# A change to a kernel

A Trainium2 kernel in raw Bass. Each change is traced through the code before it is run; then its result is given, and at the end why.

## The inputs

From the reference program:

~~~python
kernel_name = 'mk_gnn_ffn_d1_gnn_r8_1ae234'
~~~

The reference program's inputs, by name, type and shape:

~~~text
x: float32 [6250, 512]
src: int32 [100000]
dst: int32 [100000]
edge_attr_8: float32 [100000, 8]
L0_gnn_Wq: float32 [512, 512]
L0_gnn_bq: float32 [512]
L0_gnn_Wk: float32 [512, 512]
L0_gnn_bk: float32 [512]
L0_gnn_Wv: float32 [512, 512]
L0_gnn_bv: float32 [512]
L0_gnn_Wo: float32 [512, 512]
L0_gnn_bo: float32 [512]
L0_ffn_Wa: float32 [3, 160, 160]
L0_ffn_ba: float32 [3, 160]
L0_ffn_Ws: float32 [3, 160, 160]
L0_ffn_bs: float32 [3, 160]
~~~

## The kernel

This version passes the check below. Parts that the changes do not touch are left out, as marked.

~~~python
import concourse.bass as bass
from concourse import mybir
from contextlib import ExitStack
class Queue:
    def __init__(self, eng):
        self.eng, self.reached = eng, {}
    def wait_ge(self, sem, value):
        if value > self.reached.get(sem.name, 0):
            self.eng.wait_ge(sem, value)
            self.reached[sem.name] = value
def build(nc, x, src, dst, attr, wq, bq, wk, bk, wv, bv, wo, bo, waT, ba, wsT, bs, out):
    f32, i32 = mybir.dt.float32, mybir.dt.int32
    bf16, u16 = mybir.dt.bfloat16, mybir.dt.uint16
    ALU, ACT, AX = mybir.AluOpType, mybir.ActivationFunctionType, mybir.AxisListType
    N, E, D = 6250, 100000, 512
    W = 49
    TS = 782
    T = 832
    NB = T // 16
    NH = T // 8
    REC = 10
    YW = 520
    BIG = 1.0e30
    rows_of = [min(128, N - 128 * w) for w in range(W)]
    FULL = 127 * TS
# ... lines 26 to 32 stand in the diff
    ctx = ExitStack()
    with ctx:
        def sb(name, shape, dt):
            return ctx.enter_context(nc.sbuf_tensor(name, shape, dt))
        def dram(name, shape, dt):
            return nc.dram_tensor(name, shape, dt, kind="Internal").ap()
        def sem(name):
            return ctx.enter_context(nc.semaphore(name))
        def sems(name, n):
            return [sem(f"{name}{i}") for i in range(n)]
        Qd = dram("q_scratch", (W * 128, D), f32)
        Kd = dram("k_scratch", (N, D), f32)
        Vd = dram("v_scratch", (N, YW), f32)
        recd = dram("rec_scratch", (128 * T, REC), f32)
        loTd = dram("lo_rows", (TS * 128,), bf16)
        srcTd = dram("src_rows", (TS * 128,), u16)
# ... lines 49 to 52 left out
        R1 = sb("R1", [128, W * YW], f32)
        R2 = sb("R2", [128, T * REC], f32)
        R3 = sb("R3", [128, TS * REC], f32)
        rowR = sb("rowR", [128, 2, 2048], bf16)
        ident = sb("ident", [128, 128], f32)
        iotaF = sb("iotaF", [128, 128], f32)
# ... lines 59 to 67 left out
        one1 = sb("one1", [128, 1], f32)
        PS = ctx.enter_context(nc.psum_tensor("banks", [128, 8 * 512], f32))
        BK = [PS[:, 512 * i:512 * i + 512] for i in range(8)]
        def carve(base, start=0):
            at = [start]
            def take(n, dt=f32):
                words = n if dt in (f32, i32) else (n + 1) // 2
                v = base[:, at[0]:at[0] + words]
                at[0] += words
                assert at[0] <= base.shape[1], (base.name, at[0])
                return v if dt == f32 else v.bitcast(dt)
            return take
        def bcast_last(ap, n, m):
            return ap.rearrange("p (t a) -> p t a", a=1).broadcast_to([128, n, m])
        a = carve(R1)
        iotaI = a(128).bitcast(i32)
        pI = a(1).bitcast(i32)
        a(3)
        low = a(128)
        upp = a(128)
        onesf = a(128)
        W3 = [a(2048).rearrange("p (c n) -> p c n", c=4) for _ in range(3)]
        Bs = a(1536, bf16)
        ar = carve(R2)
        Bt = [ar(3 * 48, bf16).rearrange("p (r n) -> p r n", r=3) for _ in range(2)]
        Bf = [ar(48) for _ in range(2)]
        Br = [ar(48) for _ in range(2)]
        srcI = a(TS).bitcast(i32)
        dstI = a(TS).bitcast(i32)
        tI = a(TS).bitcast(i32)
        srcF = a(TS)
        hiF = a(TS)
        inv = a(TS)
        nlo0 = loS[:, 0:TS]
        rec = R3[:, :].rearrange("p (t r) -> p t r", r=REC)
        defT = rowR[:, 1, 1024:1024 + 64 * REC].bitcast(f32)
        at8 = R2[:, 0:TS * 8]
# ... lines 105 to 110 stand in the diff
        W1a = f_(192)
        W1s = f_(192)
        W1b = f_(320)
        W2t = f_(12)
# ... lines 115 to 123 stand in the diff
        GB = a2(8 * W).rearrange("p (t n) -> p t n", n=W)
        rank = a2(2 * 8).rearrange("p (a t) -> p a t", a=2)
        psel = a2(2 * 8).rearrange("p (a t) -> p a t", a=2)
        sm = [a2(8) for _ in range(6)]
        ridx = small[:, 64:96].bitcast(i32).rearrange("p (a t) -> p a t", a=4)
        scr = [a2(128) for _ in range(2)]
        xin = [ar(512) for _ in range(3)]
        xT = [a2(512).rearrange("p (c n) -> p c n", c=4) for _ in range(2)]
        stg = [a2(512), a2(512), a2(YW)]
        stV = stg[2].rearrange("p (h d) -> p h d", d=65)
        rowsS = [ar(1024, u16) for _ in range(3)]
        rowsL = [rowR[:, i // 2, 1024 * (i % 2):1024 * (i % 2) + 1024] for i in range(4)]
        st6 = small[:, 0:12].rearrange("p (a n) -> p a n", a=2)
# ... lines 137 to 149 left out
        GK = (1, 2, 6)
        s_iota = sem("s_iota")
        s_cv = sem("s_cv")
# ... lines 153 to 155 left out
        s_edge = sem("s_edge")
        s_bias = sem("s_bias")
        s_tr, s_trv, s_rows = sem("s_tr"), sem("s_trv"), sem("s_rows")
        s_fwz, s_fw = sem("s_fwz"), sem("s_fw")
        s_bl, s_bv, s_brow = sem("s_bl"), sem("s_bv"), sem("s_brow")
        s_hv, s_habs, s_ha, s_hp, s_hist = sem("s_hv"), sem("s_habs"), sem("s_ha"), sem("s_hp"), sem("s_hist")
        s_x = sems("s_xin", 3)
        s_ln, s_lnq, s_lnd = sem("s_ln"), sem("s_lnq"), sem("s_lnd")
        s_pt, s_xT, s_pj, s_stv = sem("s_pt"), sem("s_xT"), sem("s_pj"), sem("s_stv")
        s_st = sems("s_st", 3)
        s_htot, s_hcopy = sem("s_htot"), sem("s_hcopy")
        s_wid, s_widr = sem("s_wid"), sem("s_widr")
        s_rl, s_rs = sems("s_rl", 4), sems("s_rs", 3)
        s_ab, s_sh, s_at = sem("s_ab"), sem("s_sh"), sem("s_at")
# ... lines 170 to 179 stand in the diff
            unit_s[c, 0] = first
            first += 1
            if c % 8 < 7:
                unit_s[c, 1] = first
                first += 1
        assert first >= UNITS
        sc_at = [16 * sum(chn[i] for i in range(c % 4, c + 1, 4)) for c in range(NCH)]
        rank_at = [sum(chn[:c + 1]) for c in range(NCH)]
        def pv_unit(u):
            return divmod(u, 4)
        Qall = R1[:, 0:W * 512].rearrange("p (w n) -> p w n", n=512)
        L = R3[:, 0:T * 8].rearrange("p (b t h) -> p b t h", h=8, t=16)
        recS = R2[:, :].rearrange("p (b t r) -> p b t r", t=16, r=REC)
        recT = R2[:, :].rearrange("p (t r) -> p t r", r=REC)
        cw = carve(small, 1792)
        Wp = [cw(320, bf16) for _ in range(3)]
        Wr = cw(320)
        sel = [cw(36, bf16).rearrange("p (i j f) -> p i j f", i=3, j=3) for _ in range(3)]
# ... lines 198 to 209 left out
        b = carve(R2)
        KR = 16
        Kr = [b(1024) for _ in range(KR // 2)]
        ohT = [small[:, 1024 * i:1024 * i + 1024].rearrange("p (t n) -> p t n", n=128) for i in range(2)]
        c5 = carve(R3, T * 8)
        Lr = [c5(128).rearrange("p (t h) -> p t h", h=8) for _ in range(2)]
        ZB = c5(2 * 180).rearrange("p (k n) -> p k n", k=2)
        sfr = [c5(130, bf16) for _ in range(2)]
# ... lines 218 to 229 left out
        b7 = carve(R2)
        VR = 16
        s_v2 = s_k + sems("s_v2", VR - KR // 2)
        v_base = [16 * T // (KR // 2) if i < KR // 2 else 0 for i in range(VR)]
        Vr = [b7(YW) for _ in range(VR)]
        ohTb = [small[:, 2048 + 512 * i:2560 + 512 * i].bitcast(bf16).rearrange("p (t n) -> p t n", n=128) for i in range(2)]
        EZ = c5(248)
        Yall = R1[:, :].rearrange("p (w n) -> p w n", n=YW)
        YB = [PS[:, 0:1024], PS[:, 1024:2048], PS[:, 2048:3072]]
# ... lines 239 to 248 left out
        d = carve(R2)
        e_ = carve(R3)
# ... lines 251 to 253 left out
        xr = [d(512) for _ in range(XR)]
        yn = [d(512) for _ in range(2)]
        yT = [d_(512).rearrange("p (c n) -> p c n", c=4) for d_ in (d, d, e_, e_)]
        xn = [e_(512) for _ in range(4)]
        h1 = [e_(512) for _ in range(3)]
        h2 = [e_(512) for _ in range(3)]
        FT = e_(512, bf16)
        sc = [e_(192) for _ in range(SR)]
        yd = [e_(16) for _ in range(2)]
# ... lines 263 to 278 left out
        def _(e):
            q = Queue(e)
            q.wait_ge(s_z, 1)
            for p0, p1 in ((0, 112), (112, 127)):
                e.dma_start(srcI[p0:p1, :], src[p0 * TS:p1 * TS].rearrange("(p t) -> p t", t=TS)).then_inc(s_src, 16)
            e.dma_start(srcI[127:128, 0:TAIL], src[FULL:E].rearrange("(p t) -> p t", p=1)).then_inc(s_src, 16)
            q.wait_ge(s_z, 2)
            for p0, p1 in ((0, 112), (112, 127)):
                e.dma_start(dstI[p0:p1, :], dst[p0 * TS:p1 * TS].rearrange("(p t) -> p t", t=TS)).then_inc(s_dst, 16)
            e.dma_start(dstI[127:128, 0:TAIL], dst[FULL:E].rearrange("(p t) -> p t", p=1)).then_inc(s_dst, 16)
            q.wait_ge(s_iota, 3)
            for p0, p1 in ((0, 112), (112, 127)):
                e.dma_start(at8[p0:p1, :], attr[p0 * TS:p1 * TS, :].rearrange("(p t) h -> p (t h)", t=TS)).then_inc(s_attr, 16)
            e.dma_start(at8[127:128, 0:TAIL * 8], attr[FULL:E, :].rearrange("(p t) h -> p (t h)", p=1)).then_inc(s_attr, 16)
            for n, w_ in enumerate((wq, wk, wv)):
                e.dma_start(W3[n], w_.rearrange("(c p) n -> p c n", p=128)).then_inc(s_wqkv, 16)
            q.wait_ge(s_trv, 14)
            for st, dd in ((stl, loTd), (stu, srcTd)):
                e.dma_start(dd[0:768 * 128].rearrange("(c p n) -> p c n", p=128, n=128), st[:, 0:6, :]).then_inc(s_rows, 16)
                e.dma_start(dd[768 * 128:TS * 128].rearrange("(p n) -> p n", n=128), st[0:14, 6, :]).then_inc(s_rows, 16)
# ... lines 299 to 302 left out
            def unit(u):
# ... lines 304 to 314 left out
                if m == 2:
                    q.wait_ge(s_cv, 10)
# ... lines 317 to 320 left out
            for i, b_ in enumerate((bq, bk, bv)):
# ... lines 322 to 324 left out
            e.dma_start(recd.rearrange("(p a n) r -> p a (n r)", p=128, n=32),
                        defT.rearrange("p (a n) -> p a n", a=1).broadcast_to([128, T // 32, 32 * REC])).then_inc(s_def, 16)
# ... lines 327 to 329 left out
            for pi_, (wT, bb) in enumerate(((waT, ba), (wsT, bs))):
                for k_, r_ in enumerate((0, 1, 35, 36)):
                    wload(W0[k_:k_ + 1, 128 * pi_:128 * pi_ + 128], wT[0, r_:r_ + 1, 0:128])
                    wload(W0[k_:k_ + 1, 256 + 32 * pi_:288 + 32 * pi_], wT[0, r_:r_ + 1, 128:160])
# ... lines 334 to 343 left out
                wload(b2r[:, 2 * pi_:2 * pi_ + 2], bb[2:3, 100:102].broadcast_to([128, 2]))
# ... lines 345 to 352 left out
            for k_ in range(NCH):
                if k_ in unit_h:
                    unit(unit_h[k_])
# ... lines 356 to 358 left out
            e.dma_start(widr[:, :], widd[0:T].rearrange("(a t) -> a t", a=1).broadcast_to([8, T])).then_inc(s_widr, 16)
            def s_rows_of(c):
                n = chn[c]
# ... lines 362 to 364 left out
                e.dma_start(rowsL[c % 4][:, 0:128 * n], loTd[1024 * c:1024 * c + 128 * n]
                            .rearrange("(a n) -> a n", a=1).broadcast_to([128, 128 * n])).then_inc(s_rl[c % 4], 16)
                if c >= 3:
                    q.wait_ge(s_rank, rank_at[c - 3])
                e.dma_start(rowsS[c % 3][:, 0:128 * n], srcTd[1024 * c:1024 * c + 128 * n]
                            .rearrange("(a n) -> a n", a=1).broadcast_to([128, 128 * n])).then_inc(s_rs[c % 3], 16)
# ... lines 371 to 384 left out
            q.wait_ge(s_rank, TS)
            e.dma_start(R2[:, :], recd.rearrange("(p t) r -> p (t r)", p=128)).then_inc(s_rec, 16)
# ... lines 387 to 390 left out
            def rows2(b_):
                e.dma_start(rowR[:, b_ % 2, :], loSd[2048 * b_:2048 * b_ + 2048]
                            .rearrange("(a n) -> a n", a=1).broadcast_to([128, 2048])).then_inc(s_r[b_ % 2], 16)
            def flags(b_):
                e.dma_start(sfr[b_ % 2][:, 0:128], sfd[2048 * b_:2048 * b_ + 2048].rearrange("(t a n) -> t a n", a=1, n=128)
                            .broadcast_to([16, 8, 128])).then_inc(s_sf[b_ % 2], 16)
# ... lines 397 to 408 left out
            e.dma_start(tAB[0:8, :, :], endd.rearrange("(a k t) -> a k t", a=1, k=2)[:, :, 0:T].broadcast_to([8, 2, T])).then_inc(s_lfe, 16)
# ... lines 410 to 448 left out
            for w in pair(G - 1):
                f_store(w)
            for g in range(G - 4, G):
                q.wait_ge(s_out[g % 4], 32 * (g // 4) + 16 * len(pair(g)))
        @block.gpsimd
        def _(e):
            q = Queue(e)
            last_rec, last_node = e.alloc_register("last_rec"), e.alloc_register("last_node")
            e.reg_mov(last_rec, 128 * T - 1)
            e.reg_mov(last_node, N - 1)
            e.iota(iotaI, pattern=[[1, 128]], base=0, channel_multiplier=0).then_inc(s_iota, 1)
            e.iota(pI, pattern=[[0, 1]], base=0, channel_multiplier=1).then_inc(s_iota, 1)
            e.memset(R2[:, TAIL * 8:TS * 8], 0.0).then_inc(s_iota, 1)
# ... lines 462 to 475 stand in the diff
                q.wait_ge(s_def, 16)
                q.wait_ge(s_ridx, c + 1)
                for j in range(chn[c]):
                    e.indirect_dma_start(recd, bass.IndirectOffsetOnAxis(ap=ridx[:, c % 4, j:j + 1], axis=0), rec[:, 8 * c + j, :], None,
                                         bounds_check=last_rec, oob_is_err=False).then_inc(s_sc[c % 4], 16)
            q.wait_ge(s_loS, 2)
            q.wait_ge(s_L, 1)
            q.wait_ge(s_wb, 8)
            for i in range(3):
                q.wait_ge(s_st[i], 16 * W)
            q.wait_ge(s_pj, 3 * W)
            q.wait_ge(s_stv, 3 * W)
            for t in range(T):
# ... lines 489 to 493 left out
            e.memset(R1[:, 0:YP * YW], 0.0).then_inc(s_y0p, 1)
# ... lines 495 to 507 left out
        def _(e):
            q = Queue(e)
            def unit(u):
# ... lines 511 to 523 left out
                i = 3 * w + m
                bank = BK[4 + i % 2]
                to, of = stg[m][0:n, :], bank[0:n, :]
                if m == 2:
                    to, of = stV[0:n, :, 0:64], of.rearrange("p (h d) -> p h d", d=64)
                q.wait_ge(s_pj, i + 1)
                q.wait_ge(s_st[i % 3], 16 * (i // 3))
                e.activation(to, of, ACT.Copy, scale=0.125 if m == 0 else 1.0).then_inc(s_stv, 1)
            def ln_root(w):
                n, k = rows_of[w], w % 2
                q.wait_ge(s_ln, 3 * w + 3)
                e.activation(rs[0:n, k, 1:2], rs[0:n, k, 0:1], ACT.Sqrt).then_inc(s_lnq, 1)
            nabs = 0
            for c in range(NCH + AHEAD):
# ... lines 538 to 555 stand in the diff
                n = chn[c]
                q.wait_ge(s_rl[c % 4], 16 * (c // 4 + 1))
                q.wait_ge(s_sg, c - 2)
                e.activation(AT[c % 3][:, 0:n, :], rowsL[c % 4][:, 0:128 * n].rearrange("p (t n) -> p t n", n=128),
                             ACT.Abs, bias=npidx[:, 0:1]).then_inc(s_at, 1)
                q.wait_ge(s_at, 2 * c + 1)
                e.activation(AT[c % 3][:, 0:n, :], AT[c % 3][:, 0:n, :], ACT.Relu, bias=one1[:, 0:1], scale=-1.0).then_inc(s_at, 1)
            s_at_of(0)
            s_at_of(1)
            for c in range(NCH):
                if c + 2 < NCH:
                    s_at_of(c + 2)
                for k in range(2):
                    if (c, k) in unit_s:
# ... lines 570 to 572 left out
            q.wait_ge(s_rank, TS)
# ... lines 574 to 588 left out
            def one_hot_T(h_):
# ... lines 590 to 598 left out
                e.activation(ohT[h_ % 2], rowR[:, b_ % 2, 1024 * (h_ % 2):1024 * (h_ % 2) + 1024].rearrange("p (t n) -> p t n", n=128),
                             ACT.Abs, bias=npidx[:, 0:1]).then_inc(s_oh, 1)
                q.wait_ge(s_oh, 2 * h_ + 1)
                e.activation(ohT[h_ % 2], ohT[h_ % 2], ACT.Relu, bias=one1[:, 0:1], scale=-1.0).then_inc(s_oh, 1)
            def clear_some(i):
                zz = iotaF[:, 0:120].rearrange("p (a n) -> p a n", a=1).broadcast_to([128, 13, 120])
                w0 = YP + 3 * i
                q.wait_ge(s_q1, T)
                e.activation(R1[:, w0 * YW:(w0 + 3) * YW].rearrange("p (a n) -> p a n", n=120), zz, ACT.Copy, scale=0.0).then_inc(s_y0a, 1)
# ... lines 608 to 629 left out
            def p2_pva(t):
# ... lines 631 to 633 left out
                for h in range(HA2, 8):
                    ins = e.activation(heads(Vr[t % VR], h, h + 1), heads(Vr[t % VR], h, h + 1), ACT.Copy, scale=ph[:, h:h + 1])
                ins.then_inc(s_pva, 1)
# ... lines 637 to 653 left out
            def f_FT(g):
                FB = BK[3].bitcast(bf16)
                for i, w in enumerate(pair(g)):
# ... lines 657 to 662 left out
                    ins = e.copy(o, v)
                ins.then_inc(s_FT, 1)
            def f_h1r(g):
                C = 256 * len(pair(g))
                for k_, m_ in enumerate((128, 128, 64)):
                    q.wait_ge(s_h1, 3 * g + k_ + 1)
                    q.wait_ge(s_h2, 3 * g)
                    e.activation(h1[k_][0:m_, 0:C], BK[4 + k_][0:m_, 0:C], ACT.Relu, bias=b01[0:m_, k_:k_ + 1]).then_inc(s_h1r, 1)
            def f_h2r(g, k_):
                C = 256 * len(pair(g))
                m_ = 64 if k_ == 2 else 128
                q.wait_ge(s_h2, 3 * g + k_ + 1)
                q.wait_ge(s_h3, g)
                e.activation(h2[k_][0:m_, 0:C], BK[4 + k_][0:m_, 0:C], ACT.Relu, bias=b01[0:m_, 3 + k_:4 + k_]).then_inc(s_h2r, 1)
# ... lines 677 to 706 left out
        def _(e):
            q = Queue(e)
            nv = 0
            e.memset(srcI[:, TAIL:TS], 8191).then_inc(s_z, 1)
            e.memset(dstI[:, TAIL:TS], 0).then_inc(s_z, 1)
            q.wait_ge(s_iota, 1)
            e.tensor_copy(iotaF[:, :], iotaI).then_inc(s_cv, 1)
            q.wait_ge(s_iota, 2)
            e.tensor_copy(pidx[:, :], pI).then_inc(s_cv, 1)
            q.wait_ge(s_cv, 2)
            e.tensor_scalar(ident[:, :], iotaF[:, :], pidx[:, 0:1], None, ALU.is_equal).then_inc(s_cv, 1)
            e.tensor_scalar(low, iotaF[:, :], pidx[:, 0:1], None, ALU.is_lt).then_inc(s_cv, 1)
            e.tensor_scalar(upp, iotaF[:, :], pidx[:, 0:1], None, ALU.is_gt).then_inc(s_cv, 1)
            e.memset(onesf, 1.0).then_inc(s_cv, 1)
            e.memset(ones[:, :], 1.0).then_inc(s_cv, 1)
            e.tensor_scalar(npidx[:, :], pidx[:, 0:1], -1.0, None, ALU.mult).then_inc(s_cv, 1)
            e.memset(one1[:, :], 1.0).then_inc(s_cv, 1)
            for t_ in (W1a, W1s, W1b, W2t, b01, b2r):
                e.memset(t_, 0.0).then_inc(s_fwz, 1)
            q.wait_ge(s_src, 48)
            e.tensor_copy(srcF, srcI).then_inc(s_v, 1)
            e.tensor_scalar(tI, srcI, 7, None, ALU.logical_shift_right).then_inc(s_v, 1)
            nv += 2
            q.wait_ge(s_v, nv)
            e.tensor_copy(hiF, tI).then_inc(s_edge, 1)
            q.wait_ge(s_edge, 1)
            e.scalar_tensor_tensor(rec[:, :, 8:9].rearrange("p t a -> p (t a)"), hiF, -128.0, srcF, ALU.mult, ALU.add).then_inc(s_edge, 1)
# ... lines 734 to 739 stand in the diff
                n = min(128, TS - 128 * c)
                q.wait_ge(s_tr, 2 * c + 2)
                e.tensor_copy(stl[0:n, c, :], BK[c % 2][0:n, 0:128]).then_inc(s_trv, 1)
                e.tensor_copy(stu[0:n, c, :], BK[c % 2][0:n, 128:256]).then_inc(s_trv, 1)
            def ln_stats(w):
                n, xt, k = rows_of[w], xin[w % 3], w % 2
                q.wait_ge(s_x[w % 3], 16 * (w // 3 + 1))
                e.bn_stats(st6[0:n, k, :], xt[0:n, :]).then_inc(s_ln, 1)
                q.wait_ge(s_ln, 3 * w + 1)
                e.bn_aggr(mv[0:n, k, :], st6[0:n, k, :]).then_inc(s_ln, 1)
                q.wait_ge(s_ln, 3 * w + 2)
                e.tensor_scalar(rs[0:n, k, 0:1], mv[0:n, k, 1:2], 1e-5, None, ALU.add).then_inc(s_ln, 1)
            def ln_out(w):
# ... lines 753 to 758 left out
                e.tensor_scalar(xt[0:n, :], xt[0:n, :], mv[0:n, k, 0:1], rs[0:n, k, 0:1], ALU.subtract, ALU.mult).then_inc(s_lnd, 1)
            def unit(u):
                if u >= UNITS:
                    return
                w, part = pv_unit(u)
                if part == 0 and w + 1 < W:
                    ln_stats(w + 1)
                if part == 1 and w + 1 < W:
                    ln_out(w + 1)
            def split_bias(k, n, bf, br, bt):
                e.tensor_copy(bt[0:32, 0, 0:n], bf[0:32, 0:n]).then_inc(s_bv, 1)
                q.wait_ge(s_bv, 4 * k + 1)
                e.tensor_tensor(br[0:32, 0:n], bf[0:32, 0:n], bt[0:32, 0, 0:n], ALU.subtract).then_inc(s_bv, 1)
                q.wait_ge(s_bv, 4 * k + 2)
                e.tensor_copy(bt[0:32, 1, 0:n], br[0:32, 0:n]).then_inc(s_bv, 1)
# ... lines 774 to 792 stand in the diff
                    split_bias(0, 48, Bf[0], Br[0], Bt[0])
# ... lines 794 to 803 stand in the diff
            q.wait_ge(s_hist, NCH)
            e.tensor_copy(sHt, BK[0][:, 0:W]).then_inc(s_hcopy, 1)
            e.memset(z0, 0.0).then_inc(s_v, 1)
            nv += 1
            q.wait_ge(s_htot, 2)
            e.tensor_scalar(sC, BK[1][:, 64:64 + W], 127.0, None, ALU.add).then_inc(s_v, 1)
            nv += 1
            q.wait_ge(s_v, nv)
            e.tensor_copy(sTi, sC).then_inc(s_v, 1)
            nv += 1
            q.wait_ge(s_v, nv)
            e.tensor_scalar(sTi, sTi, 7, None, ALU.logical_shift_right).then_inc(s_v, 1)
            nv += 1
# ... lines 817 to 826 left out
            e.scalar_tensor_tensor(Cs[2][:, :, 8], sC, 128.0, BK[1][:, 0:W], ALU.mult, ALU.add).then_inc(s_hcopy, 1)
# ... lines 828 to 837 left out
            e.tensor_tensor(wC, sInc.rearrange("p (a n) -> p a n", a=1).broadcast_to([128, 7, W]),
                            bcast_last(wF, 7, W), ALU.is_le).then_inc(s_v, 1)
# ... lines 840 to 845 left out
            def s_ab_of(c):
                q.wait_ge(s_sh, c - NR + 1)
                q.wait_ge(s_psel, c - NR + 1)
                build_A(c, s_ab)
                build_B(c, s_ab)
            def s_scan_of(c):
                nonlocal nv
                n = chn[c]
# ... lines 854 to 865 left out
                q.wait_ge(s_sg, c - 2)
                e.tensor_tensor_scan(Cs[c % 3].rearrange("p n t -> p (n t)"), keep9.rearrange("p n t -> p (n t)"), bank, 0.0,
                                     ALU.mult, ALU.add).then_inc(s_scan, 1)
            def s_rank_of(c, j):
                t = 8 * c + j
                q.wait_ge(s_rs[c % 3], 16 * (c // 3 + 1))
                q.wait_ge(s_place, 7 * (c - 2) + 2)
                q.wait_ge(s_rank, t - 1)
                e.scalar_tensor_tensor(scr[j % 2], rowsS[c % 3][:, 128 * j:128 * j + 128], srcF[:, t:t + 1], low,
                                       ALU.is_equal, ALU.mult, accum_out=rank[:, c % 2, j:j + 1]).then_inc(s_rank, 1)
            def place(c, i):
                n, k = chn[c], c % 2
                pf, pi, af, bf_, av = sm[0][:, 0:n], sm[1].bitcast(i32)[:, 0:n], sm[2][:, 0:n], sm[3][:, 0:n], sm[4][:, 0:n]
# ... lines 879 to 886 stand in the diff
                elif i == 2:
                    q.wait_ge(s_psel, c + 1)
                    q.wait_ge(s_rank, rank_at[c])
                    q.wait_ge(s_ridx, c)
                    e.tensor_tensor(pf, psel[:, k, 0:n], rank[:, k, 0:n], ALU.add).then_inc(s_place, 1)
                elif i == 3:
                    q.wait_ge(s_place, 7 * c + 2)
                    e.tensor_copy(pi, pf).then_inc(s_place, 1)
                elif i == 4:
                    q.wait_ge(s_place, 7 * c + 3)
                    e.tensor_scalar(pi, pi, 7, None, ALU.logical_shift_right).then_inc(s_place, 1)
                elif i == 5:
                    q.wait_ge(s_place, 7 * c + 4)
                    e.tensor_copy(af, pi).then_inc(s_place, 1)
                elif i == 6:
                    q.wait_ge(s_place, 7 * c + 5)
                    e.scalar_tensor_tensor(bf_, af, -128.0, pf, ALU.mult, ALU.add).then_inc(s_place, 1)
                elif i == 7:
                    q.wait_ge(s_place, 7 * c + 6)
                    e.tensor_tensor(av, af, inv[:, 8 * c:8 * c + n], ALU.add).then_inc(s_place, 1)
                else:
                    q.wait_ge(s_place, 7 * c + 7)
                    if c >= 4:
                        q.wait_ge(s_sc[c % 4], sc_at[c - 4])
                    e.scalar_tensor_tensor(ridx[:, c % 4, 0:n], bf_, float(T), av, ALU.mult, ALU.add).then_inc(s_ridx, 1)
# ... lines 912 to 915 left out
            for c in range(NCH + 1):
# ... lines 917 to 922 left out
                for j in range(9):
                    if c >= 1:
                        place(c - 1, j)
                    if c < NCH and j < chn[c]:
# ... lines 927 to 932 left out
            q.wait_ge(s_rank, TS)
# ... lines 934 to 944 left out
            for i in range(3):
# ... lines 946 to 948 left out
                e.tensor_copy(sel[i][0:4, i, :, :], ident[0:4, 0:4].rearrange("p (a f) -> p a f", a=1).broadcast_to([4, 3, 4])).then_inc(s_wb, 1)
# ... lines 950 to 957 left out
            for c, n in enumerate(tn):
# ... lines 959 to 963 left out
                e.tensor_tensor(sfb[0:n, c, 1:128], loT[0:n, c, 1:128], loT[0:n, c, 0:127], ALU.is_equal).then_inc(s_v, 1)
# ... lines 965 to 968 left out
                e.tensor_scalar(sfb[0:n, c, :], sfb[0:n, c, :], -1.0, BIG, ALU.add, ALU.mult).then_inc(s_sfb, 1)
            win = wins(e, "dw")
            def p1_pr(i):
                q.wait_ge(s_q1, 2 * i + 2)
                q.wait_ge(s_k[i % (KR // 2)], 32 * (i // (KR // 2) + 1))
                e.tensor_tensor(Kr[i % (KR // 2)], QB[i % 3], Kr[i % (KR // 2)], ALU.mult).then_inc(s_pr, 1)
# ... lines 975 to 996 left out
            def tile_flags(i):
                lf, ll = tAB[0:8, 0, :], tAB[0:8, 1, :]
                if i == 0:
                    q.wait_ge(s_lfe, 80)
                    q.wait_ge(s_widr, 32)
                    e.tensor_tensor(alone[0:8, :], lf, ll, ALU.is_equal).then_inc(s_flag, 1)
                elif i == 1:
                    e.tensor_tensor(pens[2][0:8, 1:T], widr[:, 1:T], widr[:, 0:T - 1], ALU.is_equal).then_inc(s_flag, 1)
                elif i == 2:
                    e.tensor_tensor(cont[0:8, 1:T], lf[:, 1:T], ll[:, 0:T - 1], ALU.is_equal).then_inc(s_flag, 1)
                elif i == 3:
                    q.wait_ge(s_flag, 3)
                    e.tensor_tensor(cont[0:8, 1:T], cont[0:8, 1:T], pens[2][0:8, 1:T], ALU.mult).then_inc(s_flag, 1)
                elif i == 4:
                    q.wait_ge(s_flag, 4)
                    e.tensor_tensor(pens[1][0:8, 1:T], cont[0:8, 1:T], alone[0:8, 0:T - 1], ALU.mult).then_inc(s_flag, 1)
                elif i == 5:
                    e.tensor_tensor(pens[2][0:8, 0:T - 1], cont[0:8, 1:T], alone[0:8, 1:T], ALU.mult).then_inc(s_flag, 1)
                elif i == 6:
                    e.tensor_scalar(pens[0][0:8, 1:T], cont[0:8, 1:T], -1.0, BIG, ALU.add, ALU.mult).then_inc(s_flag, 1)
# ... lines 1017 to 1020 left out
                elif i == 8:
                    q.wait_ge(s_flag, 9)
                    e.tensor_scalar(pens[1][0:8, :], pens[1][0:8, :], -1.0, BIG, ALU.add, ALU.mult).then_inc(s_flag, 1)
                else:
                    e.tensor_scalar(pens[2][0:8, :], pens[2][0:8, :], -1.0, BIG, ALU.add, ALU.mult).then_inc(s_flag, 1)
# ... lines 1026 to 1045 left out
            def p2_ohT(h_):
# ... lines 1047 to 1051 left out
                e.tensor_scalar(ohTb[i], rowR[:, b_ % 2, 1024 * i:1024 * i + 1024].rearrange("p (t n) -> p t n", n=128),
                                pidx[:, 0:1], None, ALU.is_equal).then_inc(s_oT, 1)
# ... lines 1054 to 1092 left out
            def p2_pv(t):
# ... lines 1094 to 1096 left out
                e.tensor_tensor(heads(Vr[t % VR], 0, HA2), heads(Vr[t % VR], 0, HA2),
                                ph[:, 0:HA2].rearrange("p (h a) -> p h a", a=1).broadcast_to([128, HA2, 65]), ALU.mult).then_inc(s_pvv, 1)
# ... lines 1099 to 1128 left out
            e.tensor_scalar(w16, iotaF[:, 0:16].rearrange("p (a n) -> p a n", a=1).broadcast_to([128, 4, 16]), -1.0, 16.0, ALU.mult, ALU.add).then_inc(s_ftz, 1)
            nfy = 0
            def f_y(w):
# ... lines 1132 to 1143 left out
                e.tensor_tensor(yn[k][0:n, :].rearrange("p (h d) -> p h d", h=8), y[:, :, 0:64],
                                s[0:n, 8:16].rearrange("p (h a) -> p h a", a=1).broadcast_to([n, 8, 64]), ALU.mult).then_inc(s_yn, 1)
# ... lines 1146 to 1164 left out
            def f_feats(ws):
                nonlocal nv
                lo_, hi_ = ws[0], len(ws)
                def views(w):
# ... lines 1169 to 1172 left out
                    fb, frb = [v.rearrange("p q (a f) -> p q a f", a=1).broadcast_to([n, 2, 3, 4]) for v in (fv, fr)]
# ... lines 1174 to 1181 left out
                for w in ws:
# ... lines 1183 to 1187 left out
                    e.tensor_scalar(xn[w % 4][0:n, :], xr[w % XR][0:n, :], mv[0:n, k, 0:1], rs[0:n, k, 0:1], ALU.subtract, ALU.mult).then_inc(s_xn, 1)
                for w in ws:
# ... lines 1190 to 1192 left out
                    e.scalar_tensor_tensor(s[0:n, 32:96].rearrange("p (a n) -> p a n", a=4), xo[0:n, 16:80].rearrange("p (a n) -> p a n", a=4), 0.5,
                                           w16[0:n, :, :], ALU.is_gt, ALU.mult).then_inc(s_fl, 1)
# ... lines 1195 to 1201 left out
                for w in ws:
                    n, s, xo, fv, fr, fb, frb, Gs = views(w)
                    e.tensor_copy(fv[:, :, 2:4], xo[0:n, 105:107].rearrange("p (a f) -> p a f", a=1).broadcast_to([n, 2, 2])).then_inc(s_fl, 1)
                for w in ws:
                    n, s, xo, fv, fr, fb, frb, Gs = views(w)
                    q.wait_ge(s_fl, at_(3, w))
                    e.tensor_scalar(s[0:n, 100:104], s[0:n, 96:100], -1.0, 16.0, ALU.mult, ALU.add).then_inc(s_fl, 1)
                for w in ws:
                    n, s, xo, fv, fr, fb, frb, Gs = views(w)
                    q.wait_ge(s_fl, at_(2, w))
                    e.tensor_tensor(s[0:n, 115:116], s[0:n, 112:113], s[0:n, 113:114], ALU.mult).then_inc(s_fl, 1)
                for w in ws:
                    n, s, xo, fv, fr, fb, frb, Gs = views(w)
                    q.wait_ge(s_fl, at_(5, w))
                    e.scalar_tensor_tensor(fv[:, :, 0:2].rearrange("p q f -> p f q"), s[0:n, 96:100].rearrange("p (f q) -> p f q", f=2), 0.0,
                                           s[0:n, 100:104].rearrange("p (f q) -> p f q", f=2), ALU.is_gt, ALU.mult).then_inc(s_fl, 1)
# ... lines 1218 to 1221 left out
                for w in ws:
                    n, s, xo, fv, fr, fb, frb, Gs = views(w)
                    q.wait_ge(s_fl, at_(8, w))
                    e.tensor_tensor(s[0:n, 116:117], s[0:n, 119:120], s[0:n, 114:115], ALU.mult).then_inc(s_fl, 1)
# ... lines 1226 to 1229 left out
                for w in ws:
                    n, s, xo, fv, fr, fb, frb, Gs = views(w)
                    q.wait_ge(s_fl, at_(10, w))
                    e.tensor_scalar(s[0:n, 118:119], s[0:n, 117:118], 2.0, None, ALU.mult).then_inc(s_gates, 1)
# ... lines 1234 to 1250 left out
            def f_posts(g):
# ... lines 1252 to 1258 left out
                for i, w in enumerate(ws):
# ... lines 1260 to 1262 left out
                    e.tensor_tensor(r4, BK[7][0:n, 8 * i:8 * i + 8].rearrange("p (q c) -> p q c", q=2),
                                    b2r[0:n, :].rearrange("p (a c) -> p a c", a=1).broadcast_to([n, 2, 4]), ALU.add).then_inc(s_fz, 1)
                for i, w in enumerate(ws):
                    n, s, r4 = views(i, w)
                    q.wait_ge(s_fz, base + i + 1)
                    e.tensor_scalar(r4[:, :, 2:4], r4[:, :, 2:4], s[0:n, 116:117], None, ALU.mult).then_inc(s_fz, 1)
                for i, w in enumerate(ws):
                    n, s, r4 = views(i, w)
                    q.wait_ge(s_fz, base + m + i + 1)
                    e.scalar_tensor_tensor(r4[:, :, 0:2], r4[:, :, 0:2], s[0:n, 115:116], r4[:, :, 2:4], ALU.mult, ALU.add).then_inc(s_fz, 1)
                for i, w in enumerate(ws):
# ... lines 1274 to 1276 left out
                for i, w in enumerate(ws):
# ... lines 1278 to 1280 left out
                for h_ in range(2):
                    for i, w in enumerate(ws):
                        n, s, r4 = views(i, w)
                        q.wait_ge(s_fz, base + 4 * m + i + 1)
                        e.tensor_scalar(s[0:n, 16 * h_:16 * h_ + 16], iotaF[0:n, 0:16], r4[:, h_, 0:1], s[0:n, 118:119],
                                        ALU.is_equal, ALU.mult).then_inc(s_fz, 1)
                for i, w in enumerate(ws):
                    n, s, r4 = views(i, w)
                    e.tensor_scalar(s[0:n, 32:33], r4[:, 1, 1:2], 0.5, s[0:n, 117:118], ALU.is_gt, ALU.mult).then_inc(s_fz, 1)
                nfz = base + 8 * m
                for i, w in enumerate(ws):
# ... lines 1292 to 1318 left out
        def _(e):
            q = Queue(e)
            for c in range(7):
                n = min(128, TS - 128 * c)
                q.wait_ge(s_edge, 2)
                q.wait_ge(s_cv, 3)
# ... lines 1325 to 1327 left out
            def unit(u):
# ... lines 1329 to 1332 left out
                if part == 0:
                    q.wait_ge(s_lnd, w + 1)
                    q.wait_ge(s_xT, w)
                    for c in range(4):
                        ins = e.transpose(BK[3][:, 128 * c:128 * c + n], xin[w % 3][0:n, 128 * c:128 * c + 128], ident[0:n, 0:n])
                    ins.then_inc(s_pt, 1)
                    return
                m = part - 1
                i = 3 * w + m
                bank = BK[4 + i % 2]
                q.wait_ge(s_xT, w + 1)
                q.wait_ge(s_wqkv, 48)
                q.wait_ge(s_stv, i - 1)
                for c in range(4):
                    e.matmul(bank[0:n, :], xT[w % 2][:, c, 0:n], W3[m][:, c, :], start=(c == 0), stop=False)
                q.wait_ge(s_cv, 7)
                q.wait_ge(s_brow, 12 * 16)
                e.matmul(bank[0:n, :], ones[0:3, 0:n], Bs[0:3, 512 * m:512 * m + 512], start=False, stop=True).then_inc(s_pj, 1)
            q.wait_ge(s_trv, 14)
            for k_ in range(NCH):
                q.wait_ge(s_hv, hv_at[k_])
# ... lines 1354 to 1360 stand in the diff
                    unit(unit_h[k_])
            q.wait_ge(s_hcopy, 1)
            e.matmul(BK[1][:, 0:W], upp, sHt, start=True, stop=True).then_inc(s_htot, 1)
            e.matmul(BK[1][:, 64:64 + W], onesf, sHt, start=True, stop=True).then_inc(s_htot, 1)
            def s_sh_of(c):
                n = chn[c]
                q.wait_ge(s_ab, 2 * c + 2)
# ... lines 1368 to 1374 stand in the diff
                q.wait_ge(s_scan, c + 1)
                q.wait_ge(s_psel, c - 2)
                q.wait_ge(s_wid, 1)
                for j in range(chn[c]):
                    ins = e.matmul(BK[GK[c % 3]][:, j * W:(j + 1) * W], AT[c % 3][:, j, :], Cs[c % 3][:, :, j], start=True, stop=True)
                ins.then_inc(s_sg, 1)
            s_sh_of(0)
            s_sh_of(1)
            s_g_of(0)
            for c in range(NCH):
                if c + 2 < NCH:
                    s_sh_of(c + 2)
                unit(unit_s[c, 0])
# ... lines 1388 to 1400 left out
            for c, n in enumerate(tn):
# ... lines 1402 to 1430 left out
            for k in range(2):
                for t in range(16):
                    ins = e.matmul(PS[0:8, 1024 * k + 64 * t:1024 * k + 64 * t + NB], ident[:, 8 * t:8 * t + 8], ZB[:, k, 0:NB], start=True, stop=True)
                ins.then_inc(s_zm, 1)
            q.wait_ge(s_z0, 4)
            q.wait_ge(s_car, 2)
            for t in range(16):
                ins = e.matmul(BK[4][:, 0:2 * NB], EZ[0:8, 120 - 8 * t:248 - 8 * t], tAB[0:8, :, :].rearrange("p k (b t) -> p k b t", t=16)[:, :, :, t],
                               start=(t == 0), stop=(t == 15))
            ins.then_inc(s_zm, 1)
# ... lines 1441 to 1443 left out
            def p2_oh(h_):
# ... lines 1445 to 1448 left out
                for j in range(8):
                    ins = e.transpose(bank[:, 128 * j:128 * j + 128], ohTb[h_ % 2][:, j, :], identb)
                ins.then_inc(s_tv, 1)
            def p2_yt(t):
# ... lines 1453 to 1458 left out
                for i in range(2):
                    ins = e.matmul(YB[t % 3][:, 512 * i:512 * i + 260], o, Vr[t % VR][:, 260 * i:260 * i + 260], start=True, stop=True)
                ins.then_inc(s_yt, 1)
# ... lines 1462 to 1473 left out
            def f_yT(w, c0=0, c1=4):
# ... lines 1475 to 1477 left out
                for c in range(c0, c1):
                    ins = e.transpose(BK[0][:, 128 * c:128 * c + n], yn[k][0:n, 128 * c:128 * c + 128], ident[0:n, 0:n])
                if c1 == 4:
                    ins.then_inc(s_ft, 1)
# ... lines 1482 to 1492 left out
            def f_fq(g):
                FB = BK[3].bitcast(bf16)
                ws = pair(g)
                for i, w in enumerate(ws):
# ... lines 1497 to 1499 left out
                    for h_ in range(2):
                        ins = e.transpose(FB[0:36, 256 * i + 128 * h_:256 * i + 128 * h_ + n], parts_of(w)[0:n, 36 * h_:36 * h_ + 36], identb[0:n, 0:n])
                ins.then_inc(s_fq, 1)
            def f_h1(g, k_):
                C = 256 * len(pair(g))
                c0, m_ = ((0, 128), (128, 128), (256, 64))[k_]
                q.wait_ge(s_FT, g + 1)
                q.wait_ge(s_h2r, 3 * (g - 1) + k_ + 1)
                e.matmul(BK[4 + k_][0:m_, 0:C], W0b[0:36, c0:c0 + m_], FT[0:36, 0:C], start=True, stop=True).then_inc(s_h1, 1)
            def f_h2(g, k_):
                C = 256 * len(pair(g))
                terms = (((W1a[:, 0:128], 0, 128), (W1b[0:64, 0:128], 2, 64)),
                         ((W1s[:, 0:128], 1, 128), (W1b[0:64, 128:256], 2, 64)),
                         ((W1a[:, 128:192], 0, 128), (W1s[:, 128:192], 1, 128), (W1b[0:64, 256:320], 2, 64)))[k_]
                m_ = 64 if k_ == 2 else 128
                q.wait_ge(s_h1r, 3 * g + 3)
                for i, (lw, hi_, kk) in enumerate(terms):
                    ins = e.matmul(BK[4 + k_][0:m_, 0:C], lw, h1[hi_][0:kk, 0:C], start=(i == 0), stop=(i == len(terms) - 1))
                ins.then_inc(s_h2, 1)
            def f_out(g, parts=(0, 1, 2, 3)):
                ws = pair(g)
                for i, w in enumerate(ws):
                    n = rows_of[w]
                    for h_ in range(2):
# ... lines 1524 to 1528 left out
                        for k_, kk in enumerate((128, 128, 64)):
                            ins = e.matmul(BK[7][0:n, 8 * i + 4 * h_:8 * i + 4 * h_ + 4], h2[k_][0:kk, c0:c0 + n],
                                           W2t[0:kk, 4 * k_:4 * k_ + 4], start=(k_ == 0), stop=(k_ == 2))
                        if 2 * i + h_ == 2 * len(ws) - 1:
                            ins.then_inc(s_h3, 1)
# ... lines 1534 to 1581 left out
def kernel(**inputs):
# ... lines 1583 to 1595 left out
    for i, (shape, dtype) in enumerate(_OUTS):
# ... lines 1597 to 1600 left out
~~~

## The check

Each version is built for the chip and then run in the instruction-level simulator with its race detector on. The run must end, and the outputs must be finite and agree with the reference within bounds. A version can fail by a data race, a semaphore race, a deadlock, NaN or inf, wrong values, a read of memory that it has not written, or a refusal by the build. The simulator fills memory that was never written with NaN and refuses most reads of bytes that still belong to an earlier tile.

## Change 1, to the kernel above

~~~diff
--- before.py
+++ after.py
@@ -26,7 +26,7 @@
     TAIL = E - FULL
     NCH = (TS + 7) // 8
     chn = [min(8, TS - 8 * c) for c in range(NCH)]
-    NR = 6
+    NR = 8
     AHEAD = 4
     UNITS = 4 * W
     tn = [min(128, T - 128 * c) for c in range(7)]
@@ -105,6 +105,10 @@
         loF = rec[:, :, 8]
         stl = a(7 * 128, bf16).rearrange("p (c n) -> p c n", c=7)
         stu = a(7 * 128, u16).rearrange("p (c n) -> p c n", c=7)
+        lo16 = a(TS, bf16)
+        hi16 = a(TS, bf16)
+        ioX = a(2 * 128, bf16).rearrange("p (g n r) -> p g n r", g=1, r=2)
+        R1_build = 8324 + 2 * (TS // 2) + 128
         f_ = carve(fw)
         W0 = f_(320)
         W0b = W0.bitcast(bf16)[:, 0:320]
@@ -115,9 +119,9 @@
         b01 = f_(6)
         b2r = f_(4)
         boS = f_(512, bf16)
-        a2 = carve(R1, 6144 + 4 + 512 + 768 + 6 * TS + 2 * 448)
-        Abf = [a2(8 * 128, bf16).rearrange("p (t n) -> p t n", n=128) for _ in range(NR)]
-        Bbf = [a2(8 * W, bf16).rearrange("p (t n) -> p t n", n=W) for _ in range(NR)]
+        a2 = carve(R1, R1_build)
+        Abf = [a2(8 * 128, bf16).rearrange("p (g n r) -> p g n r", n=128, r=2) for _ in range(NR)]
+        Bbf = [a2(8 * W, bf16).rearrange("p (g n r) -> p g n r", n=W, r=2) for _ in range(NR)]
         AT = [a2(8 * 128).rearrange("p (t n) -> p t n", n=128) for _ in range(3)]
         Cs = [a2(W * 9).rearrange("p (n t) -> p n t", t=9) for _ in range(3)]
         keep9 = a2(W * 9).rearrange("p (n t) -> p n t", t=9)
@@ -170,10 +174,10 @@
         s_carry, s_scan, s_sg, s_rank = sem("s_carry"), sem("s_scan"), sem("s_sg"), sem("s_rank")
         s_place, s_psel, s_ridx = sem("s_place"), sem("s_psel"), sem("s_ridx")
         s_sc = sems("s_sc", 4)
-        hv_at = [sum((i % 3 != 2) + (i % 5 != 1) for i in range(c + 1)) for c in range(NCH)]
-        ha_at = [sum(i % 3 == 2 for i in range(c + 1)) for c in range(NCH)]
-        hp_at = [sum(i % 5 == 1 for i in range(c + 1)) for c in range(NCH)]
-        unit_h = {k: i for i, k in enumerate(range(18, NCH, 4))}
+        hv_at = [sum((i % 6 != 2) + (i % 3 != 1) for i in range(c + 1)) for c in range(NCH)]
+        ha_at = [sum(i % 6 == 2 for i in range(c + 1)) for c in range(NCH)]
+        hp_at = [sum(i % 3 == 1 for i in range(c + 1)) for c in range(NCH)]
+        unit_h = {k: i for i, k in enumerate(range(32, NCH, 4))}
         first = len(unit_h)
         unit_s = {}
         for c in range(NCH):
@@ -462,14 +466,12 @@
             e.memset(defT, 0.0).then_inc(s_iota, 1)
             q.wait_ge(s_iota, 4)
             e.memset(defT.rearrange("p (t r) -> p t r", r=REC)[:, :, 8:9], -1.0).then_inc(s_iota, 1)
-            for c in range(1, NCH, 5):
-                n = chn[c]
-                q.wait_ge(s_edge, 1)
-                q.wait_ge(s_cv, 1)
+            for c in range(1, NCH, 3):
+                g = chn[c] // 2
+                q.wait_ge(s_edge, 7)
                 q.wait_ge(s_hist, c - NR + 1)
-                for j in range(n):
-                    ins = e.tensor_scalar(Bbf[c % NR][:, j, :], iotaF[:, 0:W], hiF[:, 8 * c + j:8 * c + j + 1], None, ALU.is_equal)
-                ins.then_inc(s_hp, 1)
+                hi_c = hi16[:, 8 * c:8 * c + 2 * g].rearrange("p (g a r) -> p g a r", a=1, r=2).broadcast_to([128, g, W, 2])
+                e.tensor_tensor(Bbf[c % NR][:, 0:g, :, :], hi_c, ioX[:, :, 0:W, :].broadcast_to([128, g, W, 2]), ALU.is_equal).then_inc(s_hp, 1)
             e.iota(wI, pattern=[[128, 7]], base=0, channel_multiplier=1).then_inc(s_iota, 1)
             for c in range(NCH):
                 q.wait_ge(s_bias, 1)
@@ -538,18 +540,18 @@
                 if c == 9:
                     q.wait_ge(s_attr, 48)
                     e.copy(rec[:, :, 0:8], at8.rearrange("p (t h) -> p t h", h=8)).then_inc(s_bias, 1)
-                if c == 20:
+                if c == 32:
                     ln_root(0)
-                if c < NCH and c % 3 == 2:
+                if c < NCH and c % 6 == 2:
                     n = chn[c]
                     q.wait_ge(s_edge, 4)
                     q.wait_ge(s_cv, 9)
                     q.wait_ge(s_hist, c - NR + 1)
                     for j in range(n):
-                        e.activation(Abf[c % NR][:, j, :], iotaF[:, :], ACT.Abs, bias=nlo0[:, 8 * c + j:8 * c + j + 1]).then_inc(s_habs, 1)
+                        e.activation(Abf[c % NR][:, j // 2, :, j % 2], iotaF[:, :], ACT.Abs, bias=nlo0[:, 8 * c + j:8 * c + j + 1]).then_inc(s_habs, 1)
                     nabs += n
                     q.wait_ge(s_habs, nabs)
-                    e.activation(Abf[c % NR][:, 0:n, :], Abf[c % NR][:, 0:n, :], ACT.Relu, bias=one1[:, 0:1], scale=-1.0).then_inc(s_ha, 1)
+                    e.activation(Abf[c % NR][:, 0:n // 2, :, :], Abf[c % NR][:, 0:n // 2, :, :], ACT.Relu, bias=one1[:, 0:1], scale=-1.0).then_inc(s_ha, 1)
                 if c - AHEAD in unit_h:
                     unit(unit_h[c - AHEAD])
             def s_at_of(c):
@@ -734,6 +736,9 @@
             e.tensor_scalar(inv, hiF, 48.5, 1048576.0, ALU.is_gt, ALU.mult).then_inc(s_edge, 1)
             q.wait_ge(s_edge, 2)
             e.tensor_scalar(nlo0, rec[:, :, 8:9].rearrange("p t a -> p (t a)"), -1.0, None, ALU.mult).then_inc(s_edge, 1)
+            e.tensor_copy(lo16, rec[:, :, 8:9].rearrange("p t a -> p (t a)")).then_inc(s_edge, 1)
+            e.tensor_copy(hi16, hiF).then_inc(s_edge, 1)
+            e.tensor_copy(ioX, iotaF[:, :].rearrange("p (g n r) -> p g n r", g=1, r=1).broadcast_to([128, 1, 128, 2])).then_inc(s_edge, 1)
             q.wait_ge(s_dst, 48)
             e.tensor_copy(rec[:, :, 9:10].bitcast(i32), dstI.rearrange("p (t a) -> p t a", a=1)).then_inc(s_edge, 1)
             for c in range(7):
@@ -774,19 +779,17 @@
                 q.wait_ge(s_bv, 4 * k + 3)
                 e.tensor_tensor(bt[0:32, 2, 0:n], br[0:32, 0:n], bt[0:32, 1, 0:n], ALU.subtract).then_inc(s_bv, 1)
             def build_A(c, sm_):
-                n = chn[c]
-                lo_c = rec[:, 8 * c:8 * c + n, 8:9].broadcast_to([128, n, 128])
-                io = iotaF[:, :].rearrange("p (a n) -> p a n", a=1).broadcast_to([128, n, 128])
-                e.tensor_tensor(Abf[c % NR][:, 0:n, :], lo_c, io, ALU.is_equal).then_inc(sm_, 1)
+                g = chn[c] // 2
+                lo_c = lo16[:, 8 * c:8 * c + 2 * g].rearrange("p (g a r) -> p g a r", a=1, r=2).broadcast_to([128, g, 128, 2])
+                e.tensor_tensor(Abf[c % NR][:, 0:g, :, :], lo_c, ioX.broadcast_to([128, g, 128, 2]), ALU.is_equal).then_inc(sm_, 1)
             def build_B(c, sm_):
-                n = chn[c]
-                hi_c = bcast_last(hiF[:, 8 * c:8 * c + n], n, W)
-                io2 = iotaF[:, 0:W].rearrange("p (a n) -> p a n", a=1).broadcast_to([128, n, W])
-                e.tensor_tensor(Bbf[c % NR][:, 0:n, :], hi_c, io2, ALU.is_equal).then_inc(sm_, 1)
+                g = chn[c] // 2
+                hi_c = hi16[:, 8 * c:8 * c + 2 * g].rearrange("p (g a r) -> p g a r", a=1, r=2).broadcast_to([128, g, W, 2])
+                e.tensor_tensor(Bbf[c % NR][:, 0:g, :, :], hi_c, ioX[:, :, 0:W, :].broadcast_to([128, g, W, 2]), ALU.is_equal).then_inc(sm_, 1)
             for c in range(NCH + AHEAD):
                 if c == 12:
                     e.memset(stV[:, :, 64:65], 1.0).then_inc(s_cv, 1)
-                if c == 20:
+                if c == 32:
                     ln_stats(0)
                     ln_out(0)
                     q.wait_ge(s_bl, 64)
@@ -794,10 +797,10 @@
                     split_bias(1, 16, Bf[1], Br[1], Bt[1])
                 if c < NCH:
                     q.wait_ge(s_hist, c - NR + 1)
-                    if c % 3 != 2:
-                        q.wait_ge(s_edge, 2)
+                    q.wait_ge(s_edge, 7)
+                    if c % 6 != 2:
                         build_A(c, s_hv)
-                    if c % 5 != 1:
+                    if c % 3 != 1:
                         build_B(c, s_hv)
                 if c - AHEAD in unit_h:
                     unit(unit_h[c - AHEAD])
@@ -879,8 +882,9 @@
                 if i == 0:
                     q.wait_ge(s_sg, c + 1)
                     q.wait_ge(s_psel, c)
-                    e.tensor_tensor(GB[:, 0:n, :], BK[GK[c % 3]][:, 0:n * W].rearrange("p (t n) -> p t n", n=W),
-                                    Bbf[c % NR][:, 0:n, :], ALU.mult).then_inc(s_place, 1)
+                    e.tensor_tensor(GB[:, 0:n, :].rearrange("p (g r) n -> p g r n", r=2),
+                                    BK[GK[c % 3]][:, 0:n * W].rearrange("p (g r n) -> p g r n", n=W, r=2),
+                                    Bbf[c % NR][:, 0:n // 2, :, :].rearrange("p g n r -> p g r n"), ALU.mult).then_inc(s_place, 1)
                 elif i == 1:
                     q.wait_ge(s_place, 7 * c + 1)
                     e.tensor_reduce(psel[:, k, 0:n], GB[:, 0:n, :], AX.X, ALU.add).then_inc(s_psel, 1)
@@ -1354,7 +1358,7 @@
                 q.wait_ge(s_ha, ha_at[k_])
                 q.wait_ge(s_hp, hp_at[k_])
                 for j in range(chn[k_]):
-                    ins = e.matmul(BK[0][:, 0:W], Abf[k_ % NR][:, j, :], Bbf[k_ % NR][:, j, :],
+                    ins = e.matmul(BK[0][:, 0:W], Abf[k_ % NR][:, j // 2, :, j % 2], Bbf[k_ % NR][:, j // 2, :, j % 2],
                                    start=(k_ == 0 and j == 0), stop=(k_ == NCH - 1 and j == chn[k_] - 1))
                 ins.then_inc(s_hist, 1)
                 if k_ in unit_h:
@@ -1368,7 +1372,7 @@
                 q.wait_ge(s_scan, c - 1)
                 for j in range(n):
                     ins = e.matmul(BK[HB[c % 2]][:, 0:W * 9].rearrange("p (n t) -> p n t", t=9)[:, :, j + 1],
-                                   Abf[c % NR][:, j, :], Bbf[c % NR][:, j, :], start=True, stop=True)
+                                   Abf[c % NR][:, j // 2, :, j % 2], Bbf[c % NR][:, j // 2, :, j % 2], start=True, stop=True)
                 ins.then_inc(s_sh, 1)
             def s_g_of(c):
                 q.wait_ge(s_at, 2 * c + 2)
~~~

### Trace

1. Hunks in order.
 - `NR` 6→8: ring depth of `Abf` and `Bbf`.
 - New carves `lo16`, `hi16`, `ioX` from `a` (R1), and the constant `R1_build`.
 - `a2` now starts at `R1_build`; `Abf`/`Bbf` take pair layout `(g n r)`.
 - `hv_at`, `ha_at`, `hp_at` use new moduli; `unit_h` starts at 32.
 - GpSimd builds B for every third chunk in one `tensor_tensor`, waiting `s_edge` 7.
 - ScalarE builds A for `c % 6 == 2`, writing `[:, j // 2, :, j % 2]`; `ln_root(0)` moves to c=32.
 - VectorE adds three `s_edge` increments; `build_A`/`build_B` use bf16 pairs; the start of LN moves to 32.
 - `place` multiplies through a rearranged view.
 - PE histogram and `s_sh` matmuls index pairs.

2. `NR` and space. `R1` has 49*520 = 25480 words. The words of `a` are added up: `iotaI` 128, `pI` 1 and `a(3)` give 132; `low`, `upp`, `onesf` reach 516; `W3` 6144 reaches 6660; `Bs` 768 reaches 7428. Then six arrays of 782 words follow: `srcI` 7428–8210, `dstI` 8210–8992, `tI` 8992–9774, `srcF` 9774–10556, `hiF` 10556–11338, `inv` 11338–12120. Next `stl` 12120–12568 and `stu` 12568–13016. The new ones: `lo16` 13016–13407, `hi16` 13407–13798, `ioX` 13798–13926.

3. Does `a2` start after 13926? The old start was 6144+4+512+768+4692+896 = 13016, exactly the old end of `a`. The new line is `R1_build = 8324 + 2 * (TS // 2) + 128`, which is 8324+782+128 = 9234. The 8324 equals 13016−4692, so the six TS arrays are not counted, although `srcI = a(TS).bitcast(i32)` through `inv = a(TS)` still come from `a`. The ring therefore begins inside `tI`, 4692 words too low.

4. Slots. `Abf` takes 512 words each: slot 0 9234–9746, slot 1 9746–10258, slot 2 10258–10770, slot 3 10770–11282, slot 4 11282–11794, slot 5 11794–12306, slot 6 12306–12818, slot 7 12818–13330. `Bbf` takes 196 each: slot 0 13330–13526, slot 1 13526–13722, slot 2 13722–13918, slot 3 13918–14114. So `Abf` covers the `tI` tail, `srcF`, `hiF`, `inv`, `stl`, `stu` and most of `lo16`; `Bbf` covers the rest of `lo16`, all of `hi16`, and `ioX`. The `assert at[0] <= base.shape[1]` cannot see it, because each carve only bounds its own end: 9234 plus the printed 13796 words is 23030, below 25480.

5. Could the overlaid arrays be dead by then? `hi16` and `ioX` are operands of every chunk build; `srcF` is read in `s_rank_of` with `srcF[:, t:t + 1]`; `inv` is read in `place` step 7. They are live throughout the sort phase, so the overlap matters.

6. First trips on VectorE and GpSimd. VectorE at c=0 waits `s_edge` 7 and runs `build_A(0, s_hv)`, then `build_B(0, s_hv)`. The latter writes `Bbf` slot 0, g=4, all of 13330–13526. That contains `hi16` columns 0 to 237. GpSimd starts at c=1: `q.wait_ge(s_edge, 7)`, `q.wait_ge(s_hist, c - NR + 1)` with value −6, which is no wait. It reads `hi16[:, 8:16]`, words 13411–13415. Does anything order VectorE's write with that read? GpSimd waits on no `s_hv`; VectorE at c=0 waits on no `s_hp`, and its `s_hist` threshold is −7. `s_edge` 7 precedes both. Nothing orders them: a read/write race between two engines over the same SBUF bytes. The overview page of the Trainium skill says the engines run in parallel and synchronise only through semaphores.

7. ScalarE, c=2. It waits `s_edge` 4, `s_cv` 9, and `s_hist` at −5. It then writes `Abf` slot 2, 10258–10770, which covers `hiF` columns 0–213. The first seven `s_edge` increments are 1 `hiF`, 2 `lo`, 3 `inv`, 4 `nlo0`, 5 `lo16`, 6 `hi16`, 7 `ioX`. VectorE's `e.tensor_copy(hi16, hiF)` is the sixth, after the fourth that ScalarE waits for. `s_cv` 9 is reached before it by the printed early VectorE block. So ScalarE's write and VectorE's read of `hiF` are also unordered, a second race.

8. DMA. The sync queue after `s_trv` 14 starts the `loTd` and `srcTd` stores, reading `stl[0:128, 0:6]` and `stu`. VectorE's `build_A(5)` writes slot 5 over `stl` up to 12306, with only the `s_hist` wait at −2 and `s_edge` 7. No printed wait on `s_rows` stands in that loop, so DMA read and VectorE write are a third unordered pair.

9. Values, in case races were not reported. `build_B(0)` overwrites `hi16` columns 0–237 with ones and zeros, so chunk 3's hi keys (columns 24–31) are lost. The order would be wrong also on a serial schedule. This is met later than the race.

10. Remaining hunks. Counts: VectorE increments `s_hv` for `c % 6 != 2` and `c % 3 != 1`, matching `hv_at`; GpSimd's `range(1, NCH, 3)` matches `hp_at`; ScalarE matches `ha_at`. NCH=98, last chunk 6 wide, g=3, so no odd width appears. `unit_h` holds 17 units, 32 to 96; `unit_s` adds 98+86, total 201, above UNITS=196, so the assert holds. At c=32 VectorE issues `ln_stats(0)` and `ln_out(0)` before its own unit at c=36; ScalarE's `ln_root(0)` also stands at 32, needing `s_ln` 3 from VectorE's preceding lines, so no cycle there.

11. Operands. `ioX` is `[128,1,128,2]` broadcast on g; `hi_c` is broadcast on a size-1 dim; all are SBUF for GpSimd, which the Trainium skill requires since it cannot touch PSUM. bf16 holds 0 to 127 exactly; larger hi values for the tail 8191 give 63, also exact. PE operands step by 2 elements within a partition. The `place` product has one PSUM input, as the PSUM page allows. None of these is a refusal by itself.

12. Weighing. The build's only printed space guard does not fire. The first fault in execution is the overlap from `R1_build`: unordered accesses to `hi16` and `hiF` by VectorE, GpSimd and ScalarE with no semaphore path, present on every schedule and visible to the race detector. Corrupted keys, with wrong values, follow behind it. The forecast is a data race.

Verdict before the run: it fails with a data race (chance of passing: 3 in 100).

### Result

The version was refused by the build.

~~~text
AssertionError: tensor_tensor on nc.gpsimd: is_equal with in0 dt.bfloat16, in1 dt.bfloat16 and out dt.bfloat16 has no Pool-engine datapath: with a floating-point out the Pool engine runs only pow, or add, subtract and mult on floating-point inputs (neuron-cc: NCC_IBIR766 "the Pool engine only supports pow/add/subtract/mult for float TensorTensor", or NCC_IXCG966 / NCC_IXCG083 when in0 is a 32- or 64-bit integer); use nc.vector.tensor_tensor
  line 1602, in kernel: build(nc, *args)
  line 457, in build: @block.gpsimd
  line 474, in _: e.tensor_tensor(Bbf[c % NR][:, 0:g, :, :], hi_c, ioX[:, :, 0:W, :].broadcast_to([128, g, W, 2]), ALU.is_equal).then_inc(s_hp, 1)
~~~

## Trying a fix

The message refuses `tensor_tensor` on `nc.gpsimd`: with bf16 output the Pool engine has no `is_equal`. Its line 474 is the change's one-instruction build of `Bbf` for every third chunk. The repair must keep those chunks on GpSimd in the pair layout, because `hp_at` counts them. The old per-column `tensor_scalar` was accepted there and can write `[:, j // 2, :, j % 2]`.

Step 3's overlap must go too. Simply starting `a2` at 13926 ends at 27722, above 25480. `srcI` is dead once `s_v` is awaited, so `lo16` and `hi16` can take its 782 words; `dstI` and `tI` can use `R2` words 6256 to 7820, beyond `at8`. `a` then ends at 11452 plus `ioX` 128, or 11580, and printed `a2` ends at 25376.

~~~diff
--- before.py
+++ after.py
@@ -93,7 +93,8 @@
         Bf = [ar(48) for _ in range(2)]
         Br = [ar(48) for _ in range(2)]
-        srcI = a(TS).bitcast(i32)
-        dstI = a(TS).bitcast(i32)
-        tI = a(TS).bitcast(i32)
+        srcW = a(TS)
+        srcI = srcW.bitcast(i32)
+        dstI = R2[:, TS * 8:TS * 9].bitcast(i32)
+        tI = R2[:, TS * 9:TS * 10].bitcast(i32)
         srcF = a(TS)
         hiF = a(TS)
@@ -106,8 +107,8 @@
         stl = a(7 * 128, bf16).rearrange("p (c n) -> p c n", c=7)
         stu = a(7 * 128, u16).rearrange("p (c n) -> p c n", c=7)
-        lo16 = a(TS, bf16)
-        hi16 = a(TS, bf16)
+        lo16 = srcW[:, 0:TS // 2].bitcast(bf16)
+        hi16 = srcW[:, TS // 2:TS].bitcast(bf16)
         ioX = a(2 * 128, bf16).rearrange("p (g n r) -> p g n r", g=1, r=2)
-        R1_build = 8324 + 2 * (TS // 2) + 128
+        R1_build = 8324 + 4 * TS + 128
         f_ = carve(fw)
         W0 = f_(320)
@@ -468,9 +469,11 @@
             e.memset(defT.rearrange("p (t r) -> p t r", r=REC)[:, :, 8:9], -1.0).then_inc(s_iota, 1)
             for c in range(1, NCH, 3):
-                g = chn[c] // 2
+                n = chn[c]
                 q.wait_ge(s_edge, 7)
+                q.wait_ge(s_cv, 1)
                 q.wait_ge(s_hist, c - NR + 1)
-                hi_c = hi16[:, 8 * c:8 * c + 2 * g].rearrange("p (g a r) -> p g a r", a=1, r=2).broadcast_to([128, g, W, 2])
-                e.tensor_tensor(Bbf[c % NR][:, 0:g, :, :], hi_c, ioX[:, :, 0:W, :].broadcast_to([128, g, W, 2]), ALU.is_equal).then_inc(s_hp, 1)
+                for j in range(n):
+                    ins = e.tensor_scalar(Bbf[c % NR][:, j // 2, :, j % 2], iotaF[:, 0:W], hiF[:, 8 * c + j:8 * c + j + 1], None, ALU.is_equal)
+                ins.then_inc(s_hp, 1)
             e.iota(wI, pattern=[[128, 7]], base=0, channel_multiplier=1).then_inc(s_iota, 1)
             for c in range(NCH):
~~~

The Pool instruction returns to an accepted operation, and its last column still increments `s_hp` once per chunk. The ring now starts where `a` ends, and 104 words remain after the printed `a2` carves; the old layout left 84, so left-out carves that fitted before still fit. The awaited `s_v` orders the reads of `srcI` before the reuse of its words. The risks are left-out users of the `R2` tail or of the moved arrays, and left-out waits tied to the old layout. Chance of passing: 70 in 100.

The patched version passed the check.

The run confirms the patch as a whole; it was not run on a chip, and neither the Pool hunk nor the space hunks were tested alone. Whether left-out lines use the moved words cannot be read from the printed code; only this pass speaks to it. The patch cures the fault for the check and gives up the single Pool instruction. "has no `is_equal`" is too broad: the message refuses only `tensor_tensor`. "must keep those chunks on GpSimd" is false: `hp_at` and `hv_at` could move them. For `hiF`, `s_edge` 1 suffices.

## Why change 1 failed

The deciding rule comes from the message: with a floating-point output, a two-tensor instruction on the Pool engine may be only `pow`, or `add`, `subtract` and `mult` on floating-point inputs. The assertion fires while `build` emits the block, at the first trip, c=1, before anything is simulated. Before the change a `tensor_scalar` for each j compared one tensor with a `[128, 1]` scalar, a form the build accepts on that engine.

On a chip. The build refuses this version, so no program exists and nothing reaches a chip.

The trace in hindsight. Step 11 went wrong. It checked the Pool operands' shapes and memory and closed with "None of these is a refusal by itself", without asking whether Pool runs `ALU.is_equal` on two bf16 tensors. The change itself pointed there: it replaces a Pool `tensor_scalar` by a Pool `tensor_tensor` with the same operation, so the new form was unproven on that engine.

Step 12's ranking fails with it, since a refusal comes before any execution.

The arithmetic of steps 2 to 4 recounts correctly: `R1_build` is short by the 4692 words of six arrays. The overlap is in the code, but the races of steps 6 to 8 and the wrong values of step 9 were not run. The patched version removes that overlap together with the refused instruction, so its pass does not show what the overlap alone would have done.

To carry over. When a change puts a `tensor_tensor` on the Pool engine, in place of a `tensor_scalar` or anew, check that the Pool engine runs that ALU operation for two tensors of those dtypes, before tracing races or space: a compare with a float output is refused.
